# A change to a kernel

A Trainium2 kernel in raw Bass. Each change is traced through the code before it is run; then its result is given, and at the end why.

## The inputs

From the reference program:

~~~python
kernel_name = 'mk_seq_preln_d2_jaxref_r8_461a20'
~~~

The reference program's inputs, by name, type and shape:

~~~text
L0_attn_resid_pre: float32 [2, 1024, 256]
L0_attn_Wq: float32 [2048, 256]
L0_attn_Wk: float32 [2048, 256]
L0_attn_Wv: float32 [2048, 256]
L0_attn_Wo: float32 [256, 2048]
L0_ffn_w_gate_up: float32 [2048, 256]
L0_ffn_w_proj: float32 [256, 1024]
L1_attn_in_proj_weight: float32 [1024, 256]
L1_attn_conv1d_weight: float32 [512, 4]
L1_attn_x_proj_weight: float32 [160, 512]
L1_attn_dt_proj_weight: float32 [512, 128]
L1_attn_dt_proj_bias: float32 [512]
L1_attn_A_log: float32 [512, 16]
L1_attn_D: float32 [512]
L1_attn_out_proj_weight: float32 [256, 512]
L1_ffn_w_gate: float32 [256, 1024]
L1_ffn_w_up: float32 [256, 1024]
L1_ffn_w_down: float32 [1024, 256]
~~~

## The kernel

This version passes the check below. Parts that the changes do not touch are left out, as marked.

~~~python
import math
from contextlib import ExitStack
import numpy as np
import concourse.bass as bass
from concourse import mybir
F32 = mybir.dt.float32
F32R = mybir.dt.float32r
BF16 = mybir.dt.bfloat16
ACT = mybir.ActivationFunctionType
ALU = mybir.AluOpType
AX_X = mybir.AxisListType.X
P = 128
BANK = 512
B, S, D = 2, 1024, 256
KD = D // P
TILES = S // P
H, DH = 16, 128
PAIRS = H // 2
F = 4 * D
KF = F // P
GROUP = 64
DI, DN, DR, DC = 512, 16, 128, 4
DT = DI // P
CLIP = 1024.0
MASKED = -1.0e32
LN_EPS = 1e-5
# ... lines 27 to 33 stand in the diff
        def sem(name):
            return ctx.enter_context(nc.semaphore(name))
        def dram(name, shape, dt):
            return nc.dram_tensor(name, shape, dt).ap()
        def place(stack, name, shape, dt=F32):
            return stack.enter_context(nc.sbuf_tensor(name, shape, dt))
        x = place(ctx, "x", [P, B * TILES, D])
        ident = place(ctx, "ident", [P, P])
        ident_bf = place(ctx, "ident_bf", [P, P], BF16)
        half_neg = place(ctx, "half_neg", [P, TILES])
        stats = place(ctx, "stats", [P, TILES, 6])
        mv = place(ctx, "mv", [P, TILES, 2])
        rstd = place(ctx, "rstd", [P, TILES])
        negA = place(ctx, "negA", [P, DN * DT])
        vecs = place(ctx, "vecs", [P, DT * (DC + 2)])
        conv_w = vecs[:, 0:DT * DC]
        dt_bias = vecs[:, DT * DC:DT * (DC + 1)]
        skip_d = vecs[:, DT * (DC + 1):DT * (DC + 2)]
# ... lines 52 to 57 stand in the diff
        mem = ExitStack()
        q_raw = place(mem, "q_raw", [P, NQ])
        q_bf = place(mem, "q_bf", [P, NQ], BF16)
# ... lines 61 to 66 left out
        q_T = place(mem, "q_T", [P, NQ])
        alog = place(mem, "alog", [P, DN * DT])
        mem.close()
# ... lines 70 to 93 stand in the diff
        dn_hi = place(mem, "dn_hi", [P, KF, D], F32R)
        dn_lo = place(mem, "dn_lo", [P, KF, D], F32R)
        f_xn = place(mem, "f_xn", [P, 2, D])
        f_xh = place(mem, "f_xh", [P, 2, D], F32R)
        f_xl = place(mem, "f_xl", [P, 2, D], F32R)
        f_sg = place(mem, "f_sg", [P, 2, BANK])
# ... lines 100 to 118 left out
        mem = ExitStack()
# ... lines 120 to 159 left out
        post_mem.close()
        mem.close()
        m_xn = m_y[:, 0:2, :].rearrange("p a n -> p (a n)").rearrange("p (t d) -> p t d", d=D)
        ends = {e: sem(f"{e}_phases") for e in ("sp", "pe", "act", "dve", "pool")}
        seen = sem("seen")
        x_in_s, const_in = sem("x_in"), sem("const_in")
        q_in, q_step, q_mul, q_act, q_tp, q_ev, q_out = (sem(n) for n in (
            "q_in", "q_step", "q_mul", "q_act", "q_transposed", "q_evacuated", "q_stored"))
        pool_const = sem("pool_const")
# ... lines 169 to 179 stand in the diff
                "fw_in", "fw_hi", "fw_lo", "f_stat", "f_mv", "f_eps", "f_rstd", "f_xn", "f_xt_full", "f_xt_hi",
                "f_xt_lo", "f_gu_full", "f_silu", "f_h_done", "f_sumsq", "f_meansq", "f_inv", "f_abs",
                "f_step", "f_sparse", "f_ht_full", "f_ht_hi", "f_ht_lo", "f_dn_full", "f_res", "out_stored"))
        (mw_in, mw_hi, mw_lo, m_pad, m_in_full, m_in_read, m_tap, m_conv, m_silu, m_xc_hi, m_xc_lo, m_xd_full,
         m_xd_read, m_xd_lo, m_bc_out, m_dt_full, m_dt_act, m_sp, m_pre, bc_in0, bc_in1, da_done,
         db_done, scan_done, hc_done, y_added, hc_dve, yz_done, y_hi, y_lo, m_o_full, m_o_added) = (
            sem(n) for n in (
                "mw_in", "mw_hi", "mw_lo", "m_pad", "m_in_full", "m_in_read", "m_tap", "m_conv", "m_silu",
                "m_xc_hi", "m_xc_lo", "m_xd_full", "m_xd_read", "m_xd_lo", "m_bc_out", "m_dt_full", "m_dt_act",
# ... lines 189 to 194 stand in the diff
            for other in ends:
                if other != me:
                    eng.wait_ge(ends[other], number)
        def passes(exact_weights=False):
            return ((0, 0), (1, 0)) if exact_weights else ((0, 0), (0, 1), (1, 0))
        def s_bank(n):
            return 2 * (n % 2)
# ... lines 202 to 205 left out
        def _(sp):
            for b in range(B):
                sp.dma_start(x[:, b * TILES:(b + 1) * TILES, :],
                             x_in[b].rearrange("(t p) d -> p t d", p=P)).then_inc(x_in_s, 16)
            sp.dma_start(q_raw[:, 0:KD * 2 * F], wgu0_in).then_inc(q_in, 16)
            sp.dma_start(q_raw[:, KD * 2 * F:NQ], wp0_in).then_inc(q_in, 16)
            sp.dma_start(alog[:, :], alog_in).then_inc(const_in, 16)
            sp.dma_start(vecs[:, :], vec_in).then_inc(const_in, 16)
            sp.wait_ge(q_ev, 12)
            sp.dma_start(wgu0_q, q_T[:, 0:KD * 2 * F]).then_inc(q_out, 16)
            sp.dma_start(wp0_q, q_T[:, KD * 2 * F:NQ]).then_inc(q_out, 16)
            sp.wait_ge(q_out, 32)
            sp.wait_ge(x_in_s, 32)
            sp.wait_ge(const_in, 32)
            phase_end(sp, "sp", PH_QUANT)
# ... lines 221 to 238 stand in the diff
            sp.wait_ge(fw_in, 32)
            phase_end(sp, "sp", PH_F0)
            for b in range(B):
                sp.dma_start(m_wraw[:, :], win_in).then_inc(mw_in, 16)
                at = 0
                for n, (src, cols) in enumerate(((wx_in, DT * (DR + 2 * DN)), (wdt_in, DI), (wout_in, DT * D))):
# ... lines 245 to 247 left out
                    sp.dma_start(m_wraw[:, at:at + cols] if at + cols <= 2 * KD * DI else m_delta[:, 0, 0:cols],
# ... lines 249 to 272 left out
            with sp.Fori(0, B * TILES // 2) as it:
                sp.wait_ge(f_res, (it + B * TILES // 2) * 2 + 2 + 2)
                sp.sem_inc(seen, 1)
                sp.dma_start(out[bass.ds(it * 2 * P, 2 * P), :].rearrange("(t p) d -> p t d", p=P),
                             x[:, bass.ds(it * 2, 2), :]).then_inc(out_s, 16)
            sp.wait_ge(out_s, 16 * (B * TILES // 2))
        def pe_norm(pe, n, xn, LN=None):
            for half in range(2):
                for k in range(KD):
                    for t in range(4):
                        if k == 0:
                            pe.wait_ge(n_xn, TILES * n + 4 * half + t + 1)
# ... lines 285 to 316 stand in the diff
            n = (qt + 1) * P
            if n <= P:
                return 0, n, [(0, 2 * P)]
            if n <= BANK:
                return 0, n, [(0, n)]
# ... lines 322 to 348 stand in the diff
                idx = first + j
                r0 = max(0, j - 4 * g)
                pe.wait_ge(pt_read, p * 24 + (idx + 1))
                for r in range(r0, 4):
# ... lines 353 to 359 stand in the diff
                r0 = max(0, j - 4 * g)
                pe.wait_ge(pt_read, p * 24 + (idx + 1 + 2))
                if j == 0:
                    pe.wait_ge(z_read, p * 4 + (2 * u + g + 1))
                    pe.wait_ge(v_read, p * 2 + 2)
                mm = nc.tensor.matmul(ps[:, 6 + g, r0 * P:BANK], v_sb[:, j, u * DH:(u + 1) * DH],
# ... lines 366 to 397 stand in the diff
                    mm = nc.tensor.matmul(cols, z_sb[:, h, t * P:(t + 1) * P], wo_sb[:, h, :],
                                          start=(h == 0), stop=(h == H - 1))
                mm.then_inc(o_full, 1)
        def pe_ffn(pe, kind, n_bodies):
            first = kind * n_bodies
            exact = kind == 0
            def xt(p):
                for j in range(2):
                    pe.wait_ge(f_xn_s, p * 2 + (j + 1))
                    for k in range(KD):
                        mm = nc.tensor.transpose(ps[:, 4, j * D + k * P:j * D + (k + 1) * P],
                                                 f_xn[:, j, k * P:(k + 1) * P], ident[:, :])
                    mm.then_inc(f_xt, 1)
            def gate_up(p, j):
                pe.wait_ge(f_xt_lo, p + 1)
                for c in range(2):
                    s = 2 * j + c
                    pe.wait_ge(f_hd, p * 4 + (s + 1))
                    for half in range(2):
                        seq = [(a, w, k) for a, w in passes(exact) for k in range(KD)]
                        for i, (a, w, k) in enumerate(seq):
                            mm = nc.tensor.matmul(ps[:, 2 * (s % 2) + half, :],
# ... lines 420 to 423 left out
            def down(p, j):
                for q in range(2):
# ... lines 426 to 430 left out
                    for i in range(4):
                        blk = 4 * q + i
                        mm = nc.tensor.transpose(ps[:, 5 + q, i * P:(i + 1) * P],
# ... lines 434 to 437 left out
                seq = [(a, w, k) for a, w in passes(exact) for k in range(KF)]
                for i, (a, w, k) in enumerate(seq):
                    mm = nc.tensor.matmul(ps[:, 7, j * D:(j + 1) * D], (f_hh, f_hl)[a][:, j, k * P:(k + 1) * P],
# ... lines 441 to 456 left out
        def pe_mamba_pre(pe, b):
            for e in range(2 * DT):
                for c in range(2):
# ... lines 460 to 462 left out
                    seq = [(a, w, k) for a, w in passes() for k in range(KD)]
# ... lines 464 to 481 left out
            for e in range(DT):
# ... lines 483 to 485 left out
                for c in range(2):
                    if e == 0:
                        pe.wait_ge(m_xd_lo, 2 * b + c + 1)
                    for i, (a, w) in enumerate(passes()):
                        mm = nc.tensor.matmul(ps[:, (4 + 2 * e + c) % 8, :], (wdt_hi, wdt_lo)[w][:, e * P:(e + 1) * P],
# ... lines 491 to 493 left out
        def pe_mamba_post(pe, b):
            pe.wait_ge(y_lo, DT * (b + 1))
            for t in range(TILES):
                cols = ps[:, t, 0:D]
                seq = [(a, w, k) for a, w in passes() for k in range(DT)]
                for i, (a, w, k) in enumerate(seq):
                    mm = nc.tensor.matmul(cols, (m_yh, m_yl)[a][:, k, t * P:(t + 1) * P],
# ... lines 501 to 503 left out
        def _(pe):
            pe.wait_ge(q_step, 8)
            pe.wait_ge(pool_const, 4)
            for n in range(12):
                if n >= 8:
                    pe.wait_ge(q_ev, n - 7)
                bank = ps[:, n % 8, :].bitcast(BF16)
                for i in range(4):
# ... lines 512 to 517 left out
                    mm = nc.tensor.transpose(bank[:, i * P:(i + 1) * P], q_abs[:, off:off + P], ident_bf[:, :])
# ... lines 519 to 537 left out
            pe_ffn(pe, 1, B * TILES // 2)
        def act_norm(act, n, hi):
            for half in range(2):
                for k in range(KD):
                    act.wait_ge(n_tp, 4 * n + 2 * half + k + 1)
                    nc.scalar.activation(hi[:, k, half * BANK:(half + 1) * BANK], ps[:, 2 * half + k, :],
# ... lines 544 to 556 stand in the diff
                act.wait_ge(v_full, p * 2 + (m + 1))
                act.wait_ge(pv_done, p * 24 + 3)
                nc.scalar.activation(v_sb[:, 4 * m:4 * m + 4, :].rearrange("p t n -> p (t n)"),
# ... lines 560 to 616 stand in the diff
        def act_ffn(act, kind, n_bodies):
            first = kind * n_bodies
            def xt_hi(p):
                act.wait_ge(f_xt, p * 2 + 2)
                nc.scalar.activation(f_xh[:, :, :].rearrange("p j d -> p (j d)"), ps[:, 4, :],
                                     ACT.Copy).then_inc(f_xt_hi, 1)
            def silu(p, s):
                act.wait_ge(f_gu, p * 4 + (s + 1))
                nc.scalar.activation(f_sg[:, s % 2, :], ps[:, 2 * (s % 2), :], ACT.Silu).then_inc(f_silu, 1)
# ... lines 626 to 657 left out
        def mamba_weights():
            flat3 = "p k n -> p (k n)"
# ... lines 660 to 668 left out
        def act_mamba_pre(act, b):
            act.wait_ge(m_pad, b + 1)
            for e in range(2 * DT):
                for c in range(2):
                    act.wait_ge(m_in_full, 16 * b + 2 * e + c + 1)
                    bank = ps[:, (2 * e + c) % 8, :]
# ... lines 675 to 720 left out
        def _(act):
# ... lines 722 to 752 left out
        def dve_norm(dve, n, b, xn, lo, hi):
# ... lines 754 to 762 left out
            for half in range(2):
                for k in range(KD):
                    dve.wait_ge(n_hi, 4 * n + 2 * half + k + 1)
                    cols = slice(half * BANK, (half + 1) * BANK)
                    nc.vector.tensor_tensor(lo[:, k, cols], ps[:, 2 * half + k, :], hi[:, k, cols].bitcast(F32),
                                            ALU.subtract).then_inc(n_lo, 1)
        def dve_attention(dve, b):
            first = PAIRS * b
            def head_bias(p, u):
                if not isinstance(p, int) or p != first:
                    dve.wait_ge(masked, (p - 1) * 16 + (8 * u + 8))
                nc.vector.tensor_scalar(bias[:, u, :], ramp[:, :], slopes[:, bass.ds((p - first) * 2 + u, 1)],
                                        None, ALU.mult).then_inc(bias_ready, 1)
            def qk(p, m):
                dve.wait_ge(hi_done, p * 4 + (m + 1))
                src = ps[:, s_bank(m):s_bank(m) + 2, :].rearrange("p a n -> p (a n)")
                if m % 2 == 0:
                    nc.vector.scalar_tensor_tensor(qk_lo[:, m, :], src, SCALE, qk_hi[:, m, :].bitcast(F32),
                                                   ALU.mult, ALU.subtract).then_inc(s_read, 1)
# ... lines 782 to 829 stand in the diff
        def dve_residual(dve, b, full, added):
            for t in range(TILES):
                dve.wait_ge(full, TILES * b + t + 1)
                nc.vector.tensor_tensor(x[:, b * TILES + t, :], ps[:, t, 0:D],
                                        x[:, b * TILES + t, :], ALU.add).then_inc(added, 1)
        def dve_ffn(dve, kind, n_bodies):
            first = kind * n_bodies
            def norm(p):
                for j in range(2):
                    row = x[:, bass.ds((p - first) * 2 + j, 1), :].rearrange("p o d -> p (o d)")
                    nc.vector.bn_stats(stats[:, j, :], row).then_inc(f_stat, 1)
                for j in range(2):
                    dve.wait_ge(f_stat, p * 2 + (j + 1))
                    dve.sem_inc(seen, 1)
                    nc.vector.bn_aggr(mv[:, j, :], stats[:, j, :]).then_inc(f_mv, 1)
                for j in range(2):
                    row = x[:, bass.ds((p - first) * 2 + j, 1), :].rearrange("p o d -> p (o d)")
                    dve.wait_ge(f_rstd, p + 1)
                    nc.vector.tensor_scalar(f_xn[:, j, :], row, mv[:, j, 0:1], rstd[:, j:j + 1],
                                            ALU.subtract, ALU.mult).then_inc(f_xn_s, 1)
# ... lines 850 to 1009 left out
        def _(dve):
# ... lines 1011 to 1063 left out
            dve_ffn(dve, 1, B * TILES // 2)
        def pool_norm(pool, n):
            pool.wait_ge(n_mv, TILES * (n + 1))
            nc.gpsimd.tensor_scalar(rstd[:, :], mv[:, :, 1], LN_EPS, None, ALU.add).then_inc(n_eps, 1)
            pool.wait_ge(n_eps, n + 1)
# ... lines 1069 to 1098 stand in the diff
        def pool_ffn(pool, kind, n_bodies):
            first = kind * n_bodies
            def norm(p):
                pool.wait_ge(f_mv, p * 2 + 2)
                pool.sem_inc(seen, 1)
                nc.gpsimd.tensor_scalar(rstd[:, 0:2], mv[:, 0:2, 1], LN_EPS, None, ALU.add).then_inc(f_eps, 1)
                pool.wait_ge(f_eps, p + 1)
                nc.gpsimd.tensor_tensor(rstd[:, 0:2], rstd[:, 0:2], half_neg[:, 0:2], ALU.pow).then_inc(f_rstd, 1)
            def body(p, last):
                if kind == 0:
                    for j in range(2):
                        pool.wait_ge(f_ss, p * 2 + (j + 1))
                        pool.wait_ge(f_res, p * 2 + (j + 1))
                        pool.sem_inc(seen, 1)
                        nc.gpsimd.tensor_scalar(f_inv[:, j:j + 1], f_ssq[:, j:j + 1], 1.0 / F, RMS_EPS,
                                                ALU.mult, ALU.add).then_inc(f_ssp, 1)
# ... lines 1115 to 1123 left out
        def pool_mamba_scan(pool, b):
            with pool.Fori(0, DN // 2) as it:
                for v in range(2):
                    for e in range(DT - 1):
# ... lines 1128 to 1133 left out
                        nc.gpsimd.tensor_tensor(m_y[:, e, :], m_y[:, e, :], m_h[:, e, :],
                                                ALU.add).then_inc(y_added, 1)
        @block.gpsimd
        def _(pool):
            nc.gpsimd.memset(ident[:, :], 0.0).then_inc(pool_const, 1)
            nc.gpsimd.memset(ident_bf[:, :], 0.0).then_inc(pool_const, 1)
            pool.wait_ge(pool_const, 2)
            for m in (ident, ident_bf):
                nc.gpsimd.affine_select(out=m[:, :], in_=m[:, :], compare_op=ALU.not_equal, fill=1.0, base=0,
                                        pattern=[[-1, P]], channel_multiplier=1).then_inc(pool_const, 1)
            nc.gpsimd.memset(half_neg[:, :], -0.5).then_inc(pool_const, 1)
# ... lines 1145 to 1160 stand in the diff
                phase_end(pool, "pool", LN_A[b] + 2)
            pool_ffn(pool, 0, B * TILES // 2)
            phase_end(pool, "pool", PH_F0)
# ... lines 1164 to 1170 left out
            pool_ffn(pool, 1, B * TILES // 2)
# ... lines 1172 to 1174 left out
def kernel(L0_attn_resid_pre, L0_attn_Wq, L0_attn_Wk, L0_attn_Wv, L0_attn_Wo, L0_ffn_w_gate_up, L0_ffn_w_proj,
# ... lines 1176 to 1180 left out
    def rows(w):
        w = np.asarray(w)
        return w.reshape(-1, P, w.shape[1]).transpose(1, 0, 2).reshape(P, -1)
# ... lines 1184 to 1195 stand in the diff
        "win_in": rows(np.asarray(L1_attn_in_proj_weight).T),
        "wx_in": rows(np.asarray(L1_attn_x_proj_weight).T),
        "wdt_in": rows(np.asarray(L1_attn_dt_proj_weight).T),
        "wout_in": rows(np.asarray(L1_attn_out_proj_weight).T),
        "vec_in": np.concatenate([channels(L1_attn_conv1d_weight), channels(L1_attn_dt_proj_bias),
                                  channels(L1_attn_D)], axis=1),
        "alog_in": np.asarray(L1_attn_A_log).reshape(DT, P, DN).transpose(1, 2, 0).reshape(P, DN * DT),
        "wgu1_in": rows(np.concatenate([np.asarray(L1_ffn_w_gate), np.asarray(L1_ffn_w_up)], axis=1)),
# ... lines 1204 to 1213 left out
~~~

## The check

Each version is built for the chip and then run in the instruction-level simulator with its race detector on. The run must end, and the outputs must be finite and agree with the reference within bounds. A version can fail by a data race, a semaphore race, a deadlock, NaN or inf, wrong values, a read of memory that it has not written, or a refusal by the build. The simulator fills memory that was never written with NaN and refuses most reads of bytes that still belong to an earlier tile.

## Change 1, to the kernel above

~~~diff
--- before.py
+++ after.py
@@ -27,7 +27,7 @@
 RMS_EPS = float(np.finfo(np.float32).eps)
 SCALE = 1.0 / math.sqrt(DH)
 BIG = 3.0e38
-def program(nc, x_in, slopes_in, wqkv_in, wo_in, wgu0_in, wp0_in, win_in, wx_in, wdt_in,
+def program(nc, x_in, slopes_in, wqk_in, wv_in, wo_in, wgu0_in, wp0_in, win_in, wx_in, wdt_in,
             wout_in, vec_in, alog_in, wgu1_in, wdn1_in, out):
     ctx = ExitStack()
     with ctx:
@@ -52,6 +52,7 @@
         ps = ctx.enter_context(nc.psum_tensor("ps", [P, 8, BANK], F32))
         wgu0_q = dram("wgu0_q", (P, KD * 2 * F), F32)
         wp0_q = dram("wp0_q", (P, KF * D), F32)
+        z_dram = dram("z_dram", (P, H * S), F32)
         bc_dram = dram("bc_dram", (B * 2 * DN, S), F32)
         NQ = KD * 2 * F + KF * D
         NG = NQ // GROUP
@@ -70,24 +71,32 @@
         mem = ExitStack()
         a_xh = place(mem, "a_xh", [P, KD, S], F32R)
         a_xl = place(mem, "a_xl", [P, KD, S], F32R)
-        w_raw = place(mem, "w_raw", [P, KD, 3, 2 * DH])
-        w_hi = place(mem, "w_hi", [P, KD, 3, 2 * DH], F32R)
-        w_lo = place(mem, "w_lo", [P, KD, 3, 2 * DH], F32R)
+        wqk_raw = place(mem, "wqk_raw", [P, KD, 2, 2 * DH])
+        wqk_hi = place(mem, "wqk_hi", [P, KD, 2, 2 * DH], F32R)
+        wqk_lo = place(mem, "wqk_lo", [P, KD, 2, 2 * DH], F32R)
+        wv_raw = place(mem, "wv_raw", [P, KD, 2 * DH])
+        wv_hi = place(mem, "wv_hi", [P, KD, 2 * DH], F32R)
+        wv_lo = place(mem, "wv_lo", [P, KD, 2 * DH], F32R)
         qk_hi = place(mem, "qk_hi", [P, 4, S], F32R)
         qk_lo = place(mem, "qk_lo", [P, 4, S], F32R)
         v_sb = place(mem, "v_sb", [P, TILES, 2 * DH])
         ramp = place(mem, "ramp", [P, S])
         bias = place(mem, "bias", [P, 2, S])
         slopes = place(mem, "slopes", [P, H])
-        prob = [place(mem, "prob0", [P, 4, S // 2]), place(mem, "prob1", [P, 4, S])]
+        prob = place(mem, "prob", [P, TILES * (TILES + 1) // 2 * P])
         pt = place(mem, "pt", [P, 3, BANK])
         nmax = place(mem, "nmax", [P, 16])
         rsum = place(mem, "rsum", [P, 16])
         rinv = place(mem, "rinv", [P, 16])
+        z_buf = place(mem, "z_buf", [P, 2, BANK])
+        mem.close()
+        a_xn = prob[:, 0:TILES * D].rearrange("p (t d) -> p t d", d=D)
+        mem = ExitStack()
         z_sb = place(mem, "z_sb", [P, H, S])
+        wo_sb = place(mem, "wo_sb", [P, H, D])
         mem.close()
-        a_xn = prob[1][:, :, :].rearrange("p a n -> p (a n)")[:, 0:TILES * D].rearrange("p (t d) -> p t d", d=D)
-        wo_sb = prob[1][:, :, :].rearrange("p a n -> p (a n)").rearrange("p (h d) -> p h d", d=D)
+        def causal_row(qt):
+            return qt * (qt + 1) // 2 * P, (qt + 1) * P
         mem = ExitStack()
         gu_hi = place(mem, "gu_hi", [P, KD, 2 * F], F32R)
         gu_lo = place(mem, "gu_lo", [P, KD, 2 * F], F32R)
@@ -169,11 +178,11 @@
         n_stat, n_mv, n_eps, n_rstd, n_xn, n_tp, n_hi, n_lo = (sem(n) for n in (
             "n_stat", "n_mv", "n_eps", "n_rstd", "n_xn", "n_transposed", "n_hi", "n_lo"))
         (w_in, w_hi_s, w_lo_s, s_full, s_read, hi_done, v_full, v_read, bias_ready, masked, exp_done,
-         recip_done, norm_done, pt_full, pt_read, pv_done, z_read, wo_in_s, o_full, o_added) = (
+         recip_done, norm_done, pt_full, pt_read, pv_done, z_read, z_st0, z_st1, wo_in_s, o_full, o_added) = (
             sem(n) for n in (
                 "w_in", "w_hi_ready", "w_lo_ready", "s_full", "s_read", "qk_hi_ready", "v_full", "v_read",
                 "bias_ready", "scores_masked", "exp_done", "recip_done", "norm_done", "pt_full", "pt_read",
-                "pv_done", "z_read", "wo_in", "o_full", "o_added"))
+                "pv_done", "z_read", "z_stored0", "z_stored1", "wo_in", "o_full", "o_added"))
         (fw_in, fw_hi, fw_lo, f_stat, f_mv, f_eps, f_rstd, f_xn_s, f_xt, f_xt_hi, f_xt_lo, f_gu, f_silu, f_hd,
          f_ss, f_ssp, f_inv_s, f_absd, f_step, f_sp, f_ht, f_ht_hi, f_ht_lo, f_dn, f_res, out_s) = (
             sem(n) for n in (
@@ -189,6 +198,7 @@
                 "m_softplus", "m_pre", "bc_in0", "bc_in1", "da_done", "db_done",
                 "scan_done", "hc_done", "y_added", "hc_dve", "yz_done", "y_hi", "y_lo", "m_o_full", "m_o_added"))
         bc_in = (bc_in0, bc_in1)
+        z_st = (z_st0, z_st1)
         block = ctx.enter_context(nc.Block())
         def phase_end(eng, me, number):
             eng.drain().then_inc(ends[me], 1)
@@ -221,18 +231,37 @@
             for b in range(B):
                 first = PAIRS * b
                 phase_end(sp, "sp", LN_A[b])
-                if b == 0:
-                    sp.dma_start(slopes[:, :], slopes_in).then_inc(const_in, 16)
-                sp.dma_start(w_raw[:, :, :, :], wqkv_in[0]).then_inc(w_in, 16)
-                with sp.Fori(1, PAIRS) as q:
-                    sp.wait_ge(w_lo_s, q + first)
-                    sp.sem_inc(seen, 1)
-                    sp.dma_start(w_raw[:, :, :, :].rearrange("p a b c -> p (a b c)"),
-                                 wqkv_in[bass.ds(q, 1)].rearrange("o p k m c -> (o p) (k m c)")).then_inc(w_in, 16)
-                sp.wait_ge(w_in, 16 * PAIRS * (b + 1))
+                sp.dma_start(slopes[:, :], slopes_in).then_inc(const_in, 16)
+                def weights(q):
+                    sp.dma_start(wqk_raw[:, :, :, :].rearrange("p k m c -> p (k m c)"),
+                                 wqk_in[bass.ds(q, 1)].rearrange("o p n -> (o p) n")).then_inc(w_in, 16)
+                    sp.dma_start(wv_raw[:, :, :].rearrange("p k c -> p (k c)"),
+                                 wv_in[bass.ds(q, 1)].rearrange("o p n -> (o p) n")).then_inc(w_in, 16)
+                def pair(q, load):
+                    for u in range(2):
+                        for g in range(2):
+                            sp.wait_ge(z_read, (q + first) * 4 + (2 * u + g + 1 + 2))
+                            sp.sem_inc(seen, 1)
+                            sp.dma_start(z_dram[:, bass.ds((q * 2 + u) * S + g * BANK, BANK)],
+                                         z_buf[:, g, :]).then_inc(z_st[g], 16)
+                            if load and u == 0 and g == 0:
+                                sp.wait_ge(w_lo_s, (q + first) * 2 + 4)
+                                sp.sem_inc(seen, 1)
+                                weights(q + 2)
+                weights(0)
+                sp.wait_ge(w_lo_s, first * 2 + 2)
+                weights(1)
+                with sp.Fori(0, PAIRS - 2) as q:
+                    pair(q, True)
+                pair(PAIRS - 2, False)
+                pair(PAIRS - 1, False)
+                sp.wait_ge(w_in, 32 * PAIRS * (b + 1))
+                for g in range(2):
+                    sp.wait_ge(z_st[g], 16 + 16 * H * (b + 1))
                 phase_end(sp, "sp", LN_A[b] + 1)
-                sp.dma_start(wo_sb, wo_in).then_inc(wo_in_s, 16)
-                sp.wait_ge(wo_in_s, 16 * (b + 1))
+                sp.dma_start(z_sb[:, :, :].rearrange("p h s -> p (h s)"), z_dram).then_inc(wo_in_s, 16)
+                sp.dma_start(wo_sb[:, :, :], wo_in).then_inc(wo_in_s, 16)
+                sp.wait_ge(wo_in_s, 32 * (b + 1))
                 phase_end(sp, "sp", LN_A[b] + 2)
             sp.dma_start(gu_hi[:, :, :].bitcast(F32).rearrange("p k n -> p (k n)"), wgu0_q).then_inc(fw_in, 16)
             sp.dma_start(dn_hi[:, :, :].bitcast(F32).rearrange("p k n -> p (k n)"), wp0_q).then_inc(fw_in, 16)
@@ -285,32 +314,38 @@
                         mm = nc.tensor.transpose(ps[:, 2 * half + k, t * P:(t + 1) * P],
                                                  xn[:, 4 * half + t, k * P:(k + 1) * P], ident[:, :])
                     mm.then_inc(n_tp, 1)
-        def pe_qk(pe, p, static):
-            pe.wait_ge(w_lo_s, p + 1)
-            for m in range(4):
-                if not static:
-                    pe.wait_ge(s_read, p * 20 + (m - 1))
-                elif m >= 2:
-                    pe.wait_ge(s_read, p * 20 + (m - 1))
-                u, kind = m // 2, m % 2
-                for c in range(2):
-                    bank = ps[:, s_bank(m) + c, :]
-                    seq = [(a, w, k) for a, w in passes() for k in range(KD)]
-                    for i, (a, w, k) in enumerate(seq):
-                        mm = nc.tensor.matmul(bank, (w_hi, w_lo)[w][:, k, kind, u * DH:(u + 1) * DH],
-                                              (a_xh, a_xl)[a][:, k, c * BANK:(c + 1) * BANK],
-                                              start=(i == 0), stop=(i == len(seq) - 1))
-                mm.then_inc(s_full, 1)
+        def base(p):
+            return p * 20 + 8
+        def use_of(k, last=False):
+            if last:
+                return k - 4
+            return k - 4 + 2 * (k >= 8)
+        QK_USE = (4, 5, 14, 15)
+        NEXT_SCORES = 16
+        def pe_qk(pe, p, m, count):
+            pe.wait_ge(w_lo_s, p * 2 + 1)
+            if count is not None:
+                pe.wait_ge(s_read, count)
+            u, kind = m // 2, m % 2
+            for c in range(2):
+                bank = ps[:, s_bank(m) + c, :]
+                seq = [(a, w, k) for a, w in passes() for k in range(KD)]
+                for i, (a, w, k) in enumerate(seq):
+                    mm = nc.tensor.matmul(bank, (wqk_hi, wqk_lo)[w][:, k, kind, u * DH:(u + 1) * DH],
+                                          (a_xh, a_xl)[a][:, k, c * BANK:(c + 1) * BANK],
+                                          start=(i == 0), stop=(i == len(seq) - 1))
+            mm.then_inc(s_full, 1)
         def pe_v(pe, p):
+            pe.wait_ge(w_lo_s, p * 2 + 2)
             for m in range(2):
-                pe.wait_ge(s_read, p * 20 + (4 + 2 + m + 1))
+                pe.wait_ge(s_read, base(p) + (m - 1))
                 for t in range(4):
                     tok = (4 * m + t) * P
                     cols = ps[:, s_bank(m) + t // 2, (t % 2) * 2 * DH:(t % 2 + 1) * 2 * DH]
                     seq = [(a, w, k) for a, w in passes() for k in range(KD)]
                     for i, (a, w, k) in enumerate(seq):
                         mm = nc.tensor.matmul(cols, (a_xh, a_xl)[a][:, k, tok:tok + P],
-                                              (w_hi, w_lo)[w][:, k, 2, :],
+                                              (wv_hi, wv_lo)[w][:, k, :],
                                               start=(i == 0), stop=(i == len(seq) - 1))
                 mm.then_inc(v_full, 1)
         def score_cols(qt):
@@ -322,27 +357,25 @@
             if n < BANK + 2 * P:
                 return 2 * P, n, [(0, 2 * P), (2 * P, n)]
             return 0, n, [(0, BANK), (BANK, n)]
-        def pe_scores(pe, p, u, g, after_qk):
-            for i in range(4):
-                k = 8 * u + 4 * g + i
-                qt = 4 * g + i
-                if after_qk and i < 2:
-                    pe.wait_ge(s_read, p * 20 + (3 + i))
-                elif k in (4, 5):
-                    pe.wait_ge(v_read, p * 2 + (k - 3))
-                else:
-                    pe.wait_ge(s_read, p * 20 + (4 + k - 1))
-                o, n, cuts = score_cols(qt)
-                flat = ps[:, s_bank(k):s_bank(k) + 2, :].rearrange("p a n -> p (a n)")
-                for lo_c, hi_c in cuts:
-                    for j, (a, w) in enumerate(passes()):
-                        mm = nc.tensor.matmul(flat[:, o + lo_c:o + hi_c],
-                                              (qk_hi, qk_lo)[a][:, 2 * u, qt * P:(qt + 1) * P],
-                                              (qk_hi, qk_lo)[w][:, 2 * u + 1, lo_c:hi_c],
-                                              start=(j == 0), stop=(j == 2))
-                mm.then_inc(s_full, 1)
+        def pe_scores(pe, p, k, count):
+            u, qt = k // 8, k % 8
+            if count is None:
+                pe.wait_ge(v_read, p * 2 + (k - 3))
+            else:
+                pe.wait_ge(s_read, count)
+            o, n, cuts = score_cols(qt)
+            flat = ps[:, s_bank(k):s_bank(k) + 2, :].rearrange("p a n -> p (a n)")
+            for lo_c, hi_c in cuts:
+                for j, (a, w) in enumerate(passes()):
+                    mm = nc.tensor.matmul(flat[:, o + lo_c:o + hi_c],
+                                          (qk_hi, qk_lo)[a][:, 2 * u, qt * P:(qt + 1) * P],
+                                          (qk_hi, qk_lo)[w][:, 2 * u + 1, lo_c:hi_c],
+                                          start=(j == 0), stop=(j == 2))
+            mm.then_inc(s_full, 1)
         PT_FIRST = {(0, 0): 0, (0, 1): 4, (1, 0): 12, (1, 1): 16}
-        def pe_values(pe, p, u, g):
+        def pe_values(pe, p, u, g, between):
+            def row(r):
+                return causal_row(4 * g + r)[0]
             blocks = 4 * (g + 1)
             first = PT_FIRST[u, g]
             def transposes(j):
@@ -353,7 +386,7 @@
                     if j == 0:
                         pe.wait_ge(norm_done, p * 16 + (8 * u + 4 * g + r + 1))
                     mm = nc.tensor.transpose(ps[:, 4 + idx % 2, r * P:(r + 1) * P],
-                                             prob[g][:, r, j * P:(j + 1) * P], ident[:, :])
+                                             prob[:, row(r) + j * P:row(r) + (j + 1) * P], ident[:, :])
                 mm.then_inc(pt_full, 1)
             def product(j):
                 idx = first + j
@@ -366,32 +399,42 @@
                                       pt[:, idx % 3, r0 * P:BANK], start=(j == 0), stop=(j == blocks - 1))
                 mm.then_inc(pv_done, 1)
                 return mm
-            transposes(0)
-            for j in range(1, blocks):
-                transposes(j)
-                product(j - 1)
-            product(blocks - 1)
+            for j in range(blocks + 1):
+                for work in between.get(j, ()):
+                    work()
+                if j < blocks:
+                    transposes(j)
+                if j:
+                    product(j - 1)
         def pe_attention(pe, b):
             first = PAIRS * b
             def body(p, last):
+                B0 = base(p)
+                def score(k):
+                    use = use_of(k, last)
+                    return lambda: pe_scores(pe, p, k, None if k < 6 else B0 + (use - 1))
+                def next_score(k):
+                    return lambda: pe_scores(pe, p + 1, k, B0 + (NEXT_SCORES + k - 1))
                 pe_v(pe, p)
-                pe_scores(pe, p, 0, 1, False)
-                pe_values(pe, p, 0, 0)
-                pe_scores(pe, p, 1, 0, False)
-                pe_values(pe, p, 0, 1)
-                pe_scores(pe, p, 1, 1, False)
-                pe_values(pe, p, 1, 0)
+                pe_values(pe, p, 0, 0, {0: [score(4), score(5)], 1: [score(6)], 2: [score(7)]})
                 if not last:
-                    pe_qk(pe, p + 1, False)
-                    pe_scores(pe, p + 1, 0, 0, True)
-                pe_values(pe, p, 1, 1)
-            pe_qk(pe, first, True)
-            pe_scores(pe, first, 0, 0, True)
+                    for m in (0, 1):
+                        pe_qk(pe, p + 1, m, B0 + (QK_USE[m] - 1))
+                pe_values(pe, p, 0, 1, {1: [score(8)], 2: [score(9)], 3: [score(10)], 4: [score(11)]})
+                pe_values(pe, p, 1, 0, {0: [score(12), score(13)], 1: [score(14)], 2: [score(15)]})
+                if not last:
+                    for m in (2, 3):
+                        pe_qk(pe, p + 1, m, B0 + (QK_USE[m] - 1))
+                pe_values(pe, p, 1, 1, {} if last else {i + 1: [next_score(i)] for i in range(4)})
+            for m in range(4):
+                pe_qk(pe, first, m, None if m < 2 else 20 * first + m - 1)
+            for k in range(4):
+                pe_scores(pe, first, k, 20 * first + 4 + k - 1)
             with pe.Fori(0, PAIRS - 1) as it:
                 body(it + first, False)
             body(first + PAIRS - 1, True)
         def pe_out(pe, b):
-            pe.wait_ge(wo_in_s, 16 * (b + 1))
+            pe.wait_ge(wo_in_s, 32 * (b + 1))
             for t in range(TILES):
                 cols = ps[:, t, 0:D]
                 for h in range(H):
@@ -544,13 +587,16 @@
                                          ACT.Copy).then_inc(n_hi, 1)
         def act_attention(act, b):
             first = PAIRS * b
-            def split(p):
-                act.wait_ge(w_in, p * 16 + 16)
-                nc.scalar.activation(w_hi[:, :, :, :].rearrange("p a b c -> p (a b c)"),
-                                     w_raw[:, :, :, :].rearrange("p a b c -> p (a b c)"),
+            flat4, flat3 = "p a b c -> p (a b c)", "p a b -> p (a b)"
+            def split_qk(p):
+                act.wait_ge(w_in, p * 32 + 32)
+                nc.scalar.activation(wqk_hi[:, :, :, :].rearrange(flat4), wqk_raw[:, :, :, :].rearrange(flat4),
                                      ACT.Copy).then_inc(w_hi_s, 1)
-            def qk(p, m):
-                act.wait_ge(s_full, p * 20 + (m + 1))
+            def split_v(p):
+                nc.scalar.activation(wv_hi[:, :, :].rearrange(flat3), wv_raw[:, :, :].rearrange(flat3),
+                                     ACT.Copy).then_inc(w_hi_s, 1)
+            def qk(p, m, use):
+                act.wait_ge(s_full, use + 1)
                 nc.scalar.activation(qk_hi[:, m, :], ps[:, s_bank(m):s_bank(m) + 2, :].rearrange("p a n -> p (a n)"),
                                      ACT.Copy, scale=SCALE if m % 2 == 0 else 1.0).then_inc(hi_done, 1)
             def v(p, m):
@@ -560,57 +606,53 @@
                                      ps[:, s_bank(m):s_bank(m) + 2, :].rearrange("p a n -> p (a n)"),
                                      ACT.Copy).then_inc(v_read, 1)
             def exps(p, k):
-                g, i = (k // 4) % 2, k % 4
-                n = (4 * g + i + 1) * P
+                at, n = causal_row(k % 8)
                 act.wait_ge(masked, p * 16 + (k + 1))
-                nc.scalar.activation(prob[g][:, i, 0:n], prob[g][:, i, 0:n], ACT.Exp, bias=nmax[:, k:k + 1],
+                nc.scalar.activation(prob[:, at:at + n], prob[:, at:at + n], ACT.Exp, bias=nmax[:, k:k + 1],
                                      scale=-1.0, accum_out=rsum[:, k:k + 1]).then_inc(exp_done, 1)
-            def pts(p, idx):
+            def pts(p, u, g, j):
+                idx = PT_FIRST[u, g] + j
                 act.wait_ge(pt_full, p * 24 + (idx + 1))
                 act.wait_ge(pv_done, p * 24 + (idx + 1))
-                g = 0 if idx < 4 or 12 <= idx < 16 else 1
-                j = idx - {0: 0, 1: 4, 3: 12, 4: 16, 5: 16, 2: 4}[idx // 4]
                 r0 = max(0, j - 4 * g)
                 nc.scalar.activation(pt[:, idx % 3, r0 * P:BANK], ps[:, 4 + idx % 2, r0 * P:BANK],
                                      ACT.Copy).then_inc(pt_read, 1)
             def z(p, u, g):
-                act.wait_ge(pv_done, p * 24 + (PV_LAST[u, g] + 3))
-                nc.scalar.activation(z_sb[:, bass.ds((p - first) * 2 + u, 1), g * BANK:(g + 1) * BANK]
-                                     .rearrange("p o n -> p (o n)"), ps[:, 6 + g, :],
-                                     ACT.Copy).then_inc(z_read, 1)
-            PV_LAST = {(0, 0): 4, (0, 1): 12, (1, 0): 16, (1, 1): 24}
+                act.wait_ge(pv_done, p * 24 + (PT_FIRST[u, g] + 4 * (g + 1) + 3))
+                act.wait_ge(z_st[g], p * 32 + (16 * u + 16))
+                nc.scalar.activation(z_buf[:, g, :], ps[:, 6 + g, :], ACT.Copy).then_inc(z_read, 1)
             def body(p, last):
+                B0 = base(p)
+                if not last:
+                    split_qk(p + 1)
                 v(p, 0)
                 v(p, 1)
-                for i in range(4):
-                    pts(p, i)
-                    exps(p, 4 + i)
-                z(p, 0, 0)
-                if not last:
-                    split(p + 1)
-                for i in range(4):
-                    exps(p, 8 + i)
-                    pts(p, 4 + 2 * i)
-                    pts(p, 5 + 2 * i)
-                z(p, 0, 1)
-                for i in range(4):
-                    exps(p, 12 + i)
-                    pts(p, 12 + i)
-                z(p, 1, 0)
-                if not last:
-                    for m in range(4):
-                        qk(p + 1, m)
-                for i in range(4):
+                for u in range(2):
+                    pts(p, u, 0, 0)
+                    exps(p, 8 * u + 4)
+                    pts(p, u, 0, 1)
+                    exps(p, 8 * u + 5)
+                    pts(p, u, 0, 2)
+                    pts(p, u, 0, 3)
+                    z(p, u, 0)
+                    exps(p, 8 * u + 6)
+                    exps(p, 8 * u + 7)
                     if not last:
-                        exps(p + 1, i)
-                    pts(p, 16 + 2 * i)
-                    pts(p, 17 + 2 * i)
-                z(p, 1, 1)
-            split(first)
+                        if u == 0:
+                            split_v(p + 1)
+                        for m in (2 * u, 2 * u + 1):
+                            qk(p + 1, m, B0 + QK_USE[m])
+                    for j in range(8):
+                        pts(p, u, 1, j)
+                        if 1 <= j <= 4 and not (last and u == 1):
+                            exps(p if u == 0 else p + 1, 8 + j - 1 if u == 0 else j - 1)
+                    z(p, u, 1)
+            split_qk(first)
+            split_v(first)
             for m in range(4):
-                qk(first, m)
-            for i in range(4):
-                exps(first, i)
+                qk(first, m, 20 * first + m)
+            for k in range(4):
+                exps(first, k)
             with act.Fori(0, PAIRS - 1) as it:
                 body(it + first, False)
             body(first + PAIRS - 1, True)
@@ -782,48 +824,49 @@
                 else:
                     nc.vector.tensor_tensor(qk_lo[:, m, :], src, qk_hi[:, m, :].bitcast(F32),
                                             ALU.subtract).then_inc(s_read, 1)
-            def scores(p, k):
-                u, g, i = k // 8, (k // 4) % 2, k % 4
-                o, n, _ = score_cols(4 * g + i)
-                tile = prob[g][:, i, 0:n]
-                dve.wait_ge(s_full, p * 20 + (4 + k + 1))
+            def scores(p, k, use):
+                at, n = causal_row(k % 8)
+                o = score_cols(k % 8)[0]
+                tile = prob[:, at:at + n]
+                dve.wait_ge(s_full, use + 1)
                 flat = ps[:, s_bank(k):s_bank(k) + 2, :].rearrange("p a n -> p (a n)")
                 nc.vector.tensor_scalar(tile, flat[:, o:o + n], CLIP, -CLIP, ALU.min, ALU.max).then_inc(s_read, 1)
-                dve.wait_ge(bias_ready, p * 2 + (u + 1))
-                dve.wait_ge(s_read, p * 20 + (4 + k + 1))
+                dve.wait_ge(bias_ready, p * 2 + (k // 8 + 1))
+                dve.wait_ge(s_read, use + 1)
                 dve.sem_inc(seen, 1)
-                nc.vector.tensor_tensor_reduce(out=tile, in0=tile, in1=bias[:, u, S - n:S], scale=-1.0, scalar=BIG,
-                                               op0=ALU.add, op1=ALU.min,
+                nc.vector.tensor_tensor_reduce(out=tile, in0=tile, in1=bias[:, k // 8, S - n:S], scale=-1.0,
+                                               scalar=BIG, op0=ALU.add, op1=ALU.min,
                                                accum_out=nmax[:, k:k + 1]).then_inc(masked, 1)
             def recip(p, k):
                 dve.wait_ge(exp_done, p * 16 + (k + 1))
                 nc.vector.reciprocal(rinv[:, k:k + 1], rsum[:, k:k + 1]).then_inc(recip_done, 1)
+            def four(p, k0, use0):
+                for i in range(4):
+                    scores(p, k0 + i, use0 + i)
+                    if i:
+                        recip(p, k0 + i - 1)
+                recip(p, k0 + 3)
             def body(p, last):
-                for k in range(4, 16):
-                    scores(p, k)
-                    recip(p, k - 2)
-                    if k == 9 and not last:
-                        head_bias(p + 1, 0)
-                recip(p, 14)
-                recip(p, 15)
+                B0 = base(p)
+                four(p, 4, B0)
+                if not last:
+                    head_bias(p + 1, 0)
+                    qk(p + 1, 0)
+                    qk(p + 1, 1)
+                four(p, 8, B0 + use_of(8, last))
+                four(p, 12, B0 + use_of(12, last))
                 if not last:
                     head_bias(p + 1, 1)
-                    for m in range(4):
-                        qk(p + 1, m)
-                    for k in range(4):
-                        scores(p + 1, k)
-                        if k >= 2:
-                            recip(p + 1, k - 2)
-            dve.wait_ge(const_in, 48)
-            dve.wait_ge(pool_const, 7)
+                    qk(p + 1, 2)
+                    qk(p + 1, 3)
+                    four(p + 1, 0, B0 + NEXT_SCORES)
+            dve.wait_ge(const_in, 16 * b + 48)
+            dve.wait_ge(pool_const, 2 * b + 7)
             head_bias(first, 0)
             head_bias(first, 1)
             for m in range(4):
                 qk(first, m)
-            for k in range(4):
-                scores(first, k)
-                if k >= 2:
-                    recip(first, k - 2)
+            four(first, 0, 20 * first + 4)
             with dve.Fori(0, PAIRS - 1) as it:
                 body(it + first, False)
             body(first + PAIRS - 1, True)
@@ -1069,30 +1112,38 @@
             nc.gpsimd.tensor_tensor(rstd[:, :], rstd[:, :], half_neg[:, :], ALU.pow).then_inc(n_rstd, 1)
         def pool_attention(pool, b):
             first = PAIRS * b
-            def split(p):
-                pool.wait_ge(w_hi_s, p + 1)
+            def split_qk(p):
                 flat = "p a b c -> p (a b c)"
-                nc.gpsimd.tensor_tensor(w_lo[:, :, :, :].rearrange(flat), w_raw[:, :, :, :].rearrange(flat),
-                                        w_hi[:, :, :, :].bitcast(F32).rearrange(flat),
+                pool.wait_ge(w_hi_s, p * 2 + 1)
+                nc.gpsimd.tensor_tensor(wqk_lo[:, :, :, :].rearrange(flat), wqk_raw[:, :, :, :].rearrange(flat),
+                                        wqk_hi[:, :, :, :].bitcast(F32).rearrange(flat),
+                                        ALU.subtract).then_inc(w_lo_s, 1)
+            def split_v(p):
+                flat = "p a b -> p (a b)"
+                pool.wait_ge(w_hi_s, p * 2 + 2)
+                nc.gpsimd.tensor_tensor(wv_lo[:, :, :].rearrange(flat), wv_raw[:, :, :].rearrange(flat),
+                                        wv_hi[:, :, :].bitcast(F32).rearrange(flat),
                                         ALU.subtract).then_inc(w_lo_s, 1)
             def norm(p, k):
-                g, i = (k // 4) % 2, k % 4
-                n = (4 * g + i + 1) * P
+                at, n = causal_row(k % 8)
                 pool.wait_ge(recip_done, p * 16 + (k + 1))
                 pool.sem_inc(seen, 1)
-                nc.gpsimd.tensor_scalar(prob[g][:, i, 0:n], prob[g][:, i, 0:n], rinv[:, k:k + 1], 1.0,
+                nc.gpsimd.tensor_scalar(prob[:, at:at + n], prob[:, at:at + n], rinv[:, k:k + 1], 1.0,
                                         ALU.mult, ALU.mult).then_inc(norm_done, 1)
             def body(p, last):
-                for k in range(2, 16):
+                if not last:
+                    split_qk(p + 1)
+                for k in range(4, 16):
                     norm(p, k)
-                    if k == 8 and not last:
-                        split(p + 1)
+                    if k == 7 and not last:
+                        split_v(p + 1)
                 if not last:
-                    norm(p + 1, 0)
-                    norm(p + 1, 1)
-            split(first)
-            norm(first, 0)
-            norm(first, 1)
+                    for k in range(4):
+                        norm(p + 1, k)
+            split_qk(first)
+            split_v(first)
+            for k in range(4):
+                norm(first, k)
             with pool.Fori(0, PAIRS - 1) as it:
                 body(it + first, False)
             body(first + PAIRS - 1, True)
@@ -1145,16 +1196,16 @@
             pool.sem_inc(pv_done, 3)
             pool.sem_inc(y_added, 6)
             pool.sem_inc(hc_dve, 4)
+            pool.sem_inc(z_st0, 16)
+            pool.sem_inc(z_st1, 16)
             phase_end(pool, "pool", PH_QUANT)
             for b in range(B):
                 pool_norm(pool, b)
-                if b == 0:
-                    nc.gpsimd.iota(ramp[:, :], [[1, S]], base=-(S - P), channel_multiplier=0,
-                                   allow_small_or_imprecise_dtypes=True).then_inc(pool_const, 1)
-                    pool.wait_ge(pool_const, 6)
-                    nc.gpsimd.affine_select(out=ramp[:, :], in_=ramp[:, :], compare_op=ALU.is_ge, fill=MASKED,
-                                            base=S - P, pattern=[[-1, S]], channel_multiplier=1)\
-                        .then_inc(pool_const, 1)
+                nc.gpsimd.iota(ramp[:, :], [[1, S]], base=-(S - P), channel_multiplier=0,
+                               allow_small_or_imprecise_dtypes=True).then_inc(pool_const, 1)
+                pool.wait_ge(pool_const, 2 * b + 6)
+                nc.gpsimd.affine_select(out=ramp[:, :], in_=ramp[:, :], compare_op=ALU.is_ge, fill=MASKED,
+                                        base=S - P, pattern=[[-1, S]], channel_multiplier=1).then_inc(pool_const, 1)
                 phase_end(pool, "pool", LN_A[b])
                 pool_attention(pool, b)
                 phase_end(pool, "pool", LN_A[b] + 1)
@@ -1184,12 +1235,14 @@
     def channels(v):
         v = np.asarray(v).reshape(DT, P, -1)
         return v.transpose(1, 0, 2).reshape(P, -1)
-    qkv = np.stack([np.asarray(w) for w in (L0_attn_Wq, L0_attn_Wk, L0_attn_Wv)])
-    qkv = qkv.reshape(3, PAIRS, 2 * DH, KD, P).transpose(1, 4, 3, 0, 2)
+    def pairs(*ws):
+        w = np.stack([np.asarray(w) for w in ws]).reshape(len(ws), PAIRS, 2 * DH, KD, P)
+        return w.transpose(1, 4, 3, 0, 2).reshape(PAIRS, P, -1)
     arrays = {
         "x_in": np.asarray(L0_attn_resid_pre),
         "slopes_in": np.broadcast_to(np.array(_alibi_slopes(H), np.float32), (P, H)),
-        "wqkv_in": qkv,
+        "wqk_in": pairs(L0_attn_Wq, L0_attn_Wk),
+        "wv_in": pairs(L0_attn_Wv),
         "wo_in": rows(np.asarray(L0_attn_Wo).T).reshape(P, H, D),
         "wgu0_in": rows(L0_ffn_w_gate_up),
         "wp0_in": rows(L0_ffn_w_proj),
~~~

### Trace

**Step 1. Hunks in order.**
- `program` takes `wqk_in, wv_in` instead of `wqkv_in`, and `z_dram` [P, H*S] is added.
- The attention arena has split weights, one packed `prob` [P, 4608] and `z_buf`. `a_xn` is a view of `prob`. `z_sb` and `wo_sb` move to a new arena over the same bytes.
- `z_st0`, `z_st1` are added.
- SP: slopes per batch, two weight DMAs per pair, z stores, and a z reload with Wo.
- - PE: `pe_qk`, `pe_v`, `pe_scores` get counts from `base(p)`, and scores are interleaved into `pe_values`.
- ACT: two splits, `qk` by use, `pts` by (u,g,j), `z` into `z_buf`.
- DVE: `scores` by use, `four`, bias order, constants per batch.
- Pool: two splits, norms 4..15 then 0..3, `z_st` credit of 16, ramp per batch.
- Host: `pairs(...)`.

**Step 2. Numbering of score-bank uses.** `base(p) = p*20 + 8` follows 4 qk and 4 scores. In a non-last body PE issues scores 4..7 (uses B0+0..3), qk 0,1 (+4,+5), scores 8..11 (+6..9), 12..15 (+10..13), qk 2,3 (+14,+15), next scores 0..3 (+16..19). The next base is B0+20, so it matches. `use_of(8)=6`, `use_of(12)=10`, `QK_USE=(4,5,14,15)` and `NEXT_SCORES=16` agree. DVE increments `s_read` in the same order: four(4), qk 0,1, four(8), four(12), qk 2,3, four(p+1,0). In the last body `k-4` gives 0..11, ending at B0+12 = 20(p+1), so batch 1 starts at 160 = 20*8.

**Step 3. Banks 0..3.** Does a write ever meet an unread bank? Use n and use n-2 share banks, since `s_bank` goes by parity and the sequence alternates. PE waits `s_read >= n-1`, so uses up to n-2 are read. Example p=0, B0=8: score(8) is use 14 and waits 13, meaning use 12, qk(1,0), is read. `pe_v` waits B0-1 and B0. Scores 4 and 5 then wait `v_read` 2p+1 and 2p+2. ACT's own read of a qk bank precedes `s_read`, because DVE waits `hi_done`. In the prologue qk m=2 waits 20*first+1 and score 0 waits +3. No bank is overwritten early, and ACT and DVE never read one together.

**Step 4. qk buffers.** ACT overwrites `qk_hi[:, 0:2]` with pair p+1 after `s_full` of use B0+4 or +5, while scores 0..7 of pair p read them. PE issues those scores earlier, and the Trainium skill's TensorE page says matmuls complete in program order, so the count covers them. Rows 2,3 follow score 15 likewise. Next score 0 waits B0+15, which includes both reads for qk 0,1; `s_read` also covers `qk_lo`.

**Step 5. Packed `prob`.** Row starts are 0,128,384,768,1280,...,3584 with length 1024, ending at 4608: in bounds. One copy serves both heads. Is row 0 rewritten for u=1 while u=0's transposes read it? DVE `scores(8)` waits `s_full` of score 8, which PE issues inside values(0,1), after all transposes of values(0,0). Scores 12..15 come inside values(1,0), after values(0,1). Next scores 0..3 come inside values(1,1), after values(1,0). Scores 4..7 come after the previous values(1,1). Block j of row r is read only for j <= 4g+r, inside the row. `nmax`, `rsum`, `rinv` columns follow the same chain through `norm_done`.

**Step 6. Could the interleaving deadlock?** A middle body:
- PE score4, score5 need `v_read`, which ACT gives before any `pts`. Transposes 0 need norms 0..3, made in the previous body.
- ACT pts0, exps4; DVE s4, s5, r4, s6, r5, s7, r6, r7. Score 6 needs s4 clipped; score 7 needs s5 clipped, which precedes r4. `exps(6)` follows pts3 and z; r6 waits for it, and nothing earlier needs r6.
- PE qk(p+1,0) needs s6; qk(p+1,1) needs s7, which follows r5 and so exps5. ACT runs exps7, then qk 0,1.
- Values(0,1): transposes 0 need norm 7, available before. Score 10 at j=3 needs s8; score 11 at j=4 needs s9, before r8. ACT's exps8 follows pts j=1; score 8 precedes that transpose. exps11 follows pts j=4, after score 11.
- u=1 has the same shape: score 12 needs s10, score 13 needs s11; qk 2 needs s14, next score 0 needs qk 2.

No cycle appears. The last body drops the qk calls and the next-pair calls on every engine alike: `not (last and u == 1)` on ACT matches `{} if last` on PE.

**Step 7. Weights.** `w_in` is 32 per pair, and ACT waits `p*32 + 32`, all increments issued so far. The next load waits `w_lo_s` (q+first)*2+4, both splits of pair q+1, so no mixed partial count can satisfy it. Loads: 0, 1, then 2..7 in six trips. Overwrite of `wqk_hi` follows ACT's wait on qk 3's `s_full`; of `wv_hi`, `v_full` 2p+2. The `_lo` writes follow `w_hi_s`, hence those same matmuls. Pool's split_v(p+1) depends on ACT's exps7, not on SP, so SP waiting before storing z(0,1) stalls nobody for ever. The host order PAIRS,P,KD,kind,2*DH matches [k, kind, c].

**Step 8. z path.** ACT's z waits `z_st[g]` p*32+16u+16. With the credit of 16, p=0 needs 16 then 32; the last of batch 0 (p=7,u=1) needs 256, meaning 15 stores, each of 16. Only one store per g is in flight, since the next needs the next `z_read`. SP waits `z_read` 4p+2u+g+3, consistent with PE's older wait implying a credit of 2 (that line is unseen). Final waits are 16+256(b+1): 16 stores per g, exact. The reload comes after them and after a phase end, so `z_dram` is written in full first. `wo_in_s` is 32(b+1) for both loads.

**Step 9. Aliasing across batches.** `ramp` lies at about 74 KiB and `wo_sb` at 64 to 80 KiB. Does Pool's batch-1 iota overwrite Wo while `pe_out(0)` reads? PE's phase placement is left out. `pool_norm` comes first and waits `n_mv` TILES*2, which should follow DVE's residual, waiting `o_full` for all eight tiles. The phase end also stands between. Slopes reload after `LN_A[1]`; DVE waits `const_in` 64 and `pool_const` 9, and 5+2+2 is 9. The arena shrinks from about 180 to 114 KiB.

**Step 10. Operand rules.** Pool touches only SBUF. New DMAs are plain, fp32, on SP. The z reload row is 64 KiB exactly; the descriptor limit is counted per engine and stays small. Products into bank 6+g are interrupted only by writes to banks 0..5, so no foreign `start` clears their bits.

**Step 11. Weighing.** No fault was found in the printed lines. The riskiest access is DVE's rewrite of `prob` for the next head; `dve.wait_ge(s_full, use + 1)`, with PE's score issued after the old transposes, closes it. The remaining doubt is in unseen phase lines and builder checks. The forecast is a pass.

Verdict before the run: it passes the check (chance of passing: 86 in 100).

### Result

The version passed the check.

## Why change 1 passed

A near version read memory that it had not written, or went out of bounds:

~~~text
RuntimeError: Attempt to read data for sbuf tensor ramp (id: 36) accessed memory that's potentially conflicting with
  - wo_sb (line 39, 
~~~

From that version to this one:

~~~diff
--- before.py
+++ after.py
@@ -232,6 +232,5 @@
                 first = PAIRS * b
                 phase_end(sp, "sp", LN_A[b])
-                if b == 0:
-                    sp.dma_start(slopes[:, :], slopes_in).then_inc(const_in, 16)
+                sp.dma_start(slopes[:, :], slopes_in).then_inc(const_in, 16)
                 def weights(q):
                     sp.dma_start(wqk_raw[:, :, :, :].rearrange("p k m c -> p (k m c)"),
@@ -862,6 +861,6 @@
                     qk(p + 1, 3)
                     four(p + 1, 0, B0 + NEXT_SCORES)
-            dve.wait_ge(const_in, 48)
-            dve.wait_ge(pool_const, 7)
+            dve.wait_ge(const_in, 16 * b + 48)
+            dve.wait_ge(pool_const, 2 * b + 7)
             head_bias(first, 0)
             head_bias(first, 1)
@@ -1203,11 +1202,9 @@
             for b in range(B):
                 pool_norm(pool, b)
-                if b == 0:
-                    nc.gpsimd.iota(ramp[:, :], [[1, S]], base=-(S - P), channel_multiplier=0,
-                                   allow_small_or_imprecise_dtypes=True).then_inc(pool_const, 1)
-                    pool.wait_ge(pool_const, 6)
-                    nc.gpsimd.affine_select(out=ramp[:, :], in_=ramp[:, :], compare_op=ALU.is_ge, fill=MASKED,
-                                            base=S - P, pattern=[[-1, S]], channel_multiplier=1)\
-                        .then_inc(pool_const, 1)
+                nc.gpsimd.iota(ramp[:, :], [[1, S]], base=-(S - P), channel_multiplier=0,
+                               allow_small_or_imprecise_dtypes=True).then_inc(pool_const, 1)
+                pool.wait_ge(pool_const, 2 * b + 6)
+                nc.gpsimd.affine_select(out=ramp[:, :], in_=ramp[:, :], compare_op=ALU.is_ge, fill=MASKED,
+                                        base=S - P, pattern=[[-1, S]], channel_multiplier=1).then_inc(pool_const, 1)
                 phase_end(pool, "pool", LN_A[b])
                 pool_attention(pool, b)
~~~

The most fragile place is `ramp` in batch 1. The change puts `wo_sb` in an arena over the attention buffers. By the printed shapes `ramp` takes 74 to 78 KiB of that arena and `wo_sb` 64 to 80 KiB, so loading Wo at the end of batch 0 overwrites the whole mask ramp. Before the change `wo_sb` was a view of `prob[1]` and `z_sb` had its own space, so a ramp built once under `if b == 0:` survived.

What keeps this version right is the unguarded `nc.gpsimd.iota(ramp[:, :]` and its `affine_select`, run in both batches. The counts follow. `pool_const` stands at 5, reaches 7 in batch 0, 8 after the second iota (`2 * b + 6`), and 9 after the select, which is what DVE awaits through `2 * b + 7`.

The near version kept the guard and `dve.wait_ge(pool_const, 7)`, already met in batch 1. The message says a read of `ramp` met memory potentially conflicting with `wo_sb`. The reader is likely `head_bias`, whose `tensor_scalar` takes `ramp[:, :]`; the message does not name the instruction.

The deciding rule is the checker's, from the message: for most reads, bytes taken over by another tensor must be rewritten under the reader's own name before it reads them.

On a chip. No chip run of this version is shown, and a pass in the simulator leaves that open.

The trace in hindsight. Step 9 decided it: it placed `ramp` inside `wo_sb` and checked that 5+2+2 gives the 9 DVE awaits. It asked only whether the new iota could hit Wo too early, and never said that the batch-1 rebuild is what prevents reading a ramp that Wo has overwritten, the fault the near version shows. Step 9's order of `pe_out(0)` before the iota rests partly on PE phase lines left out and on "should follow DVE's residual". Step 8's PE credit of 2 also rests on a left-out line. The pass settles both doubts for the simulator.

To carry over. When a change overlays a later phase's buffers on an earlier phase's arena inside a loop, list the constants in the overlaid bytes that were built once. Check that each is rewritten every trip and that its reader's wait count grows with the trip or a phase end stands between.
